# Splitting the prefix stores of `sum_messages` and `sum_strands` into parts and pacing them against the row gathers

A Trainium2 kernel in raw Bass, reviewed for correctness before it was run.

## The reference

~~~python
import numpy as np
import jax
import jax.numpy as jnp
def _softmax(x, axis=-1):
    return jax.nn.softmax(x, axis=axis)
def _gelu(x):
    return jax.nn.gelu(x, approximate=True)
def _silu(x):
    return jax.nn.silu(x)
def _sigmoid(x):
    return jax.nn.sigmoid(x)
def _layernorm(x, axis=-1, eps=1e-05):
    m = jnp.mean(x, axis=axis, keepdims=True)
    v = jnp.var(x, axis=axis, keepdims=True)
    return (x - m) / jnp.sqrt(v + eps)
def _scatter_add(tgt, idx, src, axis=0):
    return tgt.at[idx].add(src)
def _segment_sum(src, seg, n):
    return jax.ops.segment_sum(src, seg, n)
kernel_name = 'mk_gnn_resnorm_d4_gnn_r8_66ef4c'
def setup_inputs(seed: int=0):
    np.random.seed(seed)
    _w = jnp.asarray
    def _rec_inputs():
        import jax
        import jax.numpy as jnp
        _gk = jax.random.key(seed)
        x = -8.776e-05 + 1 * jax.random.normal(jax.random.fold_in(_gk, 1), (6250, 128), jnp.float32)
        src = jax.random.randint(jax.random.fold_in(_gk, 2), (100000,), 0, 6250, jnp.int32)
        dst = jax.random.randint(jax.random.fold_in(_gk, 3), (100000,), 0, 6250, jnp.int32)
        _o = jnp.argsort(dst, stable=True)
        src = src[_o]
        dst = dst[_o]
        edge_type_32 = jax.random.randint(jax.random.fold_in(_gk, 13), (100000,), 0, 32, jnp.int32)
        edge_weight = jax.random.uniform(jax.random.fold_in(_gk, 14), (100000,), jnp.float32, 0.0, 0.999998)
        return (x, src, dst, edge_type_32, edge_weight)
    x, src, dst, edge_type_32, edge_weight = _rec_inputs()
    def _L0_gnn_setup():
        import jax, jax.numpy as jnp
        import numpy as np
        N = 5000
        E = 80000
        IN = 128
        H = 4
        C = 32
        key = jax.random.key(seed)
        ks = jax.random.split(key, 5)
        x = jax.random.normal(ks[0], (N, IN), dtype=jnp.float32)
        edge_index = jax.random.randint(ks[1], (2, E), 0, N, dtype=jnp.int64)
        W_lin = jax.random.normal(ks[2], (IN, H * C), dtype=jnp.float32) * 0.05
        b_lin = jnp.zeros((H * C,), dtype=jnp.float32)
        W_att = jax.random.normal(ks[3], (2 * H * C, H), dtype=jnp.float32) * 0.05
        b_att = jnp.zeros((H,), dtype=jnp.float32)
        return {'x': x, 'edge_index': edge_index, 'W_lin': W_lin, 'b_lin': b_lin, 'W_att': W_att, 'b_att': b_att}
    _L0_gnn_all = _L0_gnn_setup()
    _L0_gnn_in = {k: v for k, v in _L0_gnn_all.items() if k in ('W_lin', 'b_lin', 'W_att', 'b_att')}
    del _L0_gnn_all
    def _L1_gnn_setup():
        import jax, jax.numpy as jnp
        import numpy as np
        EPS = 0.0
        key = jax.random.key(seed)
        kx, ke, kw, k1, k2 = jax.random.split(key, 5)
        N, E, D, H = (12500, 75000, 128, 128)
        x = jax.random.normal(kx, (N, D), dtype=jnp.float32)
        edge_index = jax.random.randint(ke, (2, E), 0, N, dtype=jnp.int64)
        edge_weight = jax.random.uniform(kw, (E,), dtype=jnp.float32)
        W1 = jax.random.normal(k1, (D, H), dtype=jnp.float32) * (1.0 / np.sqrt(D))
        b1 = jnp.zeros((H,), dtype=jnp.float32)
        W2 = jax.random.normal(k2, (H, D), dtype=jnp.float32) * (1.0 / np.sqrt(H))
        b2 = jnp.zeros((D,), dtype=jnp.float32)
        return {'x': x, 'edge_index': edge_index, 'edge_weight': edge_weight, 'W1': W1, 'b1': b1, 'W2': W2, 'b2': b2}
    _L1_gnn_all = _L1_gnn_setup()
    _L1_gnn_in = {k: v for k, v in _L1_gnn_all.items() if k in ('W1', 'b1', 'W2', 'b2')}
    del _L1_gnn_all
    def _L2_gnn_setup():
        import jax, jax.numpy as jnp
        import numpy as np
        N = 3750
        E = 120000
        DIN = 128
        DOUT = 128
        R = 32
        NUM_RULES = 100
        ACTIVE = 4
        EPS = 1e-05
        key = jax.random.key(seed)
        ks = jax.random.split(key, 10)
        x = jax.random.normal(ks[0], (N, DIN), jnp.float32)
        src = jax.random.randint(ks[1], (E,), 0, N)
        dst = jax.random.randint(ks[2], (E,), 0, N)
        edge_type = jax.random.randint(ks[3], (E,), 0, R)
        rule_ids = jax.random.randint(ks[4], (ACTIVE,), 0, NUM_RULES)
        W_r = jax.random.normal(ks[5], (R, DIN, DOUT), jnp.float32) * 0.05
        Wq_w = jax.random.normal(ks[6], (DIN, DOUT), jnp.float32) * 0.05
        Wq_b = jnp.zeros((DOUT,), jnp.float32)
        Wk_w = jax.random.normal(ks[7], (3 * DIN, DOUT), jnp.float32) * 0.05
        Wk_b = jnp.zeros((DOUT,), jnp.float32)
        rule_emb = jax.random.normal(ks[8], (NUM_RULES, DIN), jnp.float32) * 0.05
        bias = jnp.zeros((DOUT,), jnp.float32)
        ln_gamma = jnp.ones((DOUT,), jnp.float32)
        ln_beta = jnp.zeros((DOUT,), jnp.float32)
        return {'x': x, 'W_r': W_r, 'Wq_w': Wq_w, 'Wq_b': Wq_b, 'Wk_w': Wk_w, 'Wk_b': Wk_b, 'rule_emb': rule_emb, 'bias': bias, 'ln_gamma': ln_gamma, 'ln_beta': ln_beta, 'src': src, 'dst': dst, 'edge_type': edge_type, 'rule_ids': rule_ids}
    _L2_gnn_all = _L2_gnn_setup()
    _L2_gnn_in = {k: v for k, v in _L2_gnn_all.items() if k in ('W_r', 'Wq_w', 'Wq_b', 'Wk_w', 'Wk_b', 'rule_emb', 'bias', 'ln_gamma', 'ln_beta', 'rule_ids')}
    del _L2_gnn_all
    def _L3_gnn_setup():
        import jax, jax.numpy as jnp
        import numpy as np
        N = 12500
        E = 200000
        D_IN = 128
        D_OUT = 128
        NEG_SLOPE = 0.2
        ALPHA = 0.2
        key = jax.random.key(seed)
        k1, k2, k3, k4, k5 = jax.random.split(key, 5)
        x = jax.random.normal(k1, (N, D_IN), dtype=jnp.float32)
        edge_index = jax.random.randint(k2, (2, E), 0, N, dtype=jnp.int64)
        W = jax.random.normal(k3, (D_IN, D_OUT), dtype=jnp.float32) / np.sqrt(D_IN)
        a_src = jax.random.normal(k4, (D_OUT,), dtype=jnp.float32) / np.sqrt(D_OUT)
        a_dst = jax.random.normal(k5, (D_OUT,), dtype=jnp.float32) / np.sqrt(D_OUT)
        bias = jnp.zeros((D_OUT,), dtype=jnp.float32)
        return {'x': x, 'edge_index': edge_index, 'W': W, 'a_src': a_src, 'a_dst': a_dst, 'bias': bias}
    _L3_gnn_all = _L3_gnn_setup()
    _L3_gnn_in = {k: v for k, v in _L3_gnn_all.items() if k in ('W', 'a_src', 'a_dst', 'bias')}
    del _L3_gnn_all
    return {'x': x, 'src': src, 'dst': dst, 'edge_type_32': edge_type_32, 'edge_weight': edge_weight, 'L0_gnn_W_lin': _L0_gnn_in['W_lin'], 'L0_gnn_b_lin': _L0_gnn_in['b_lin'], 'L0_gnn_W_att': _L0_gnn_in['W_att'], 'L0_gnn_b_att': _L0_gnn_in['b_att'], 'L1_gnn_W1': _L1_gnn_in['W1'], 'L1_gnn_b1': _L1_gnn_in['b1'], 'L1_gnn_W2': _L1_gnn_in['W2'], 'L1_gnn_b2': _L1_gnn_in['b2'], 'L2_gnn_W_r': _L2_gnn_in['W_r'], 'L2_gnn_Wq_w': _L2_gnn_in['Wq_w'], 'L2_gnn_Wq_b': _L2_gnn_in['Wq_b'], 'L2_gnn_Wk_w': _L2_gnn_in['Wk_w'], 'L2_gnn_Wk_b': _L2_gnn_in['Wk_b'], 'L2_gnn_rule_emb': _L2_gnn_in['rule_emb'], 'L2_gnn_bias': _L2_gnn_in['bias'], 'L2_gnn_ln_gamma': _L2_gnn_in['ln_gamma'], 'L2_gnn_ln_beta': _L2_gnn_in['ln_beta'], 'L2_gnn_rule_ids': _L2_gnn_in['rule_ids'], 'L3_gnn_W': _L3_gnn_in['W'], 'L3_gnn_a_src': _L3_gnn_in['a_src'], 'L3_gnn_a_dst': _L3_gnn_in['a_dst'], 'L3_gnn_bias': _L3_gnn_in['bias']}
def reference(x, src, dst, edge_type_32, edge_weight, L0_gnn_W_lin, L0_gnn_b_lin, L0_gnn_W_att, L0_gnn_b_att, L1_gnn_W1, L1_gnn_b1, L1_gnn_W2, L1_gnn_b2, L2_gnn_W_r, L2_gnn_Wq_w, L2_gnn_Wq_b, L2_gnn_Wk_w, L2_gnn_Wk_b, L2_gnn_rule_emb, L2_gnn_bias, L2_gnn_ln_gamma, L2_gnn_ln_beta, L2_gnn_rule_ids, L3_gnn_W, L3_gnn_a_src, L3_gnn_a_dst, L3_gnn_bias):
    import jax
    import jax.numpy as jnp
    def _L0_gnn_ref(x, edge_index, W_lin, b_lin, W_att, b_att):
        import jax, jax.numpy as jnp
        import numpy as np
        N = 5000
        E = 80000
        IN = 128
        H = 4
        C = 32
        n = x.shape[0]
        row, col = (edge_index[0], edge_index[1])
        xl = x @ W_lin + b_lin
        hc = xl.shape[1]
        s_i = xl @ W_att[:hc]
        s_j = xl @ W_att[hc:]
        alpha = s_i[row] + s_j[col] + b_att
        alpha = jnp.where(alpha >= 0, alpha, 0.2 * alpha)
        amax = jax.ops.segment_max(alpha, row, num_segments=n)
        alpha = jnp.exp(alpha - amax[row])
        asum = jax.ops.segment_sum(alpha, row, num_segments=n)
        alpha = alpha / (asum[row] + 1e-16)
        xh = xl.reshape(n, H, C)
        msg = alpha[:, :, None] * xh[row]
        out = jax.ops.segment_sum(msg, col, num_segments=n)
        deg = jax.ops.segment_sum(jnp.ones((row.shape[0],), xl.dtype), col, num_segments=n)
        out = jnp.where(deg[:, None, None] > 0, out, xh)
        return out.reshape(n, H * C)
    def _L1_gnn_ref(x, edge_index, edge_weight, W1, b1, W2, b2):
        import jax, jax.numpy as jnp
        import numpy as np
        EPS = 0.0
        N = x.shape[0]
        src, dst = (edge_index[0], edge_index[1])
        msg = edge_weight[:, None] * x[src]
        agg = jax.ops.segment_sum(msg, dst, num_segments=N)
        out = (1.0 + EPS) * x + agg
        h = jax.nn.relu(out @ W1 + b1)
        return h @ W2 + b2
    def _L2_gnn_ref(x, W_r, Wq_w, Wq_b, Wk_w, Wk_b, rule_emb, bias, ln_gamma, ln_beta, src, dst, edge_type, rule_ids):
        import jax, jax.numpy as jnp
        import numpy as np
        N = 3750
        E = 120000
        DIN = 128
        DOUT = 128
        R = 32
        NUM_RULES = 100
        ACTIVE = 4
        EPS = 1e-05
        n_nodes, _ = x.shape
        n_rel, _, dout = W_r.shape
        scale = 1.0 / jnp.sqrt(jnp.float32(dout))
        h_R = rule_emb[rule_ids]
        q = (x @ Wq_w + Wq_b)[dst]
        Wk1, Wk2, Wk3 = jnp.split(Wk_w, 3, axis=0)
        h_rel = W_r.mean(axis=-1)
        k_node = x @ Wk1
        k_rel = h_rel @ Wk2
        v_rule = h_R @ Wk3
        k_base = k_node[src] + k_rel[edge_type] + Wk_b
        score_base = jnp.sum(q * k_base, axis=-1)
        scores = (score_base[:, None] + q @ v_rule.T) * scale
        seg = edge_type * n_nodes + dst
        nseg = n_rel * n_nodes
        m = jax.ops.segment_max(scores, seg, num_segments=nseg)
        ex = jnp.exp(scores - m[seg])
        s = jax.ops.segment_sum(ex, seg, num_segments=nseg)
        attn = ex / s[seg]
        attn_mean = attn.mean(axis=-1)
        proj = jnp.einsum('nd,rdo->nro', x, W_r)
        msg = proj[src, edge_type] * attn_mean[:, None]
        out = jax.ops.segment_sum(msg, dst, num_segments=n_nodes) + bias
        mu = out.mean(axis=-1, keepdims=True)
        var = out.var(axis=-1, keepdims=True)
        out = (out - mu) * jax.lax.rsqrt(var + EPS) * ln_gamma + ln_beta
        return jax.nn.relu(out)
    def _L3_gnn_ref(x, edge_index, W, a_src, a_dst, bias):
        import jax, jax.numpy as jnp
        import numpy as np
        N = 12500
        E = 200000
        D_IN = 128
        D_OUT = 128
        NEG_SLOPE = 0.2
        ALPHA = 0.2
        n = x.shape[0]
        loops = jnp.arange(n, dtype=edge_index.dtype)
        src = jnp.concatenate([edge_index[0], loops])
        dst = jnp.concatenate([edge_index[1], loops])
        h = x @ W
        s_src = h @ a_src
        s_dst = h @ a_dst
        e = jax.nn.leaky_relu(s_src[src] + s_dst[dst], NEG_SLOPE)
        m = jax.ops.segment_max(e, dst, num_segments=n)
        ex = jnp.exp(e - m[dst])
        denom = jax.ops.segment_sum(ex, dst, num_segments=n)
        alpha = ex / denom[dst]
        out = jax.ops.segment_sum(h[src] * alpha[:, None], dst, num_segments=n) + bias
        return jax.nn.leaky_relu(out, ALPHA)
    edge_index = jnp.stack([src, dst])
    x = _layernorm(x + _L0_gnn_ref(x, edge_index, L0_gnn_W_lin, L0_gnn_b_lin, L0_gnn_W_att, L0_gnn_b_att), axis=-1)
    x = _layernorm(x + _L1_gnn_ref(x, edge_index, edge_weight, L1_gnn_W1, L1_gnn_b1, L1_gnn_W2, L1_gnn_b2), axis=-1)
    x = _layernorm(x + _L2_gnn_ref(x, L2_gnn_W_r, L2_gnn_Wq_w, L2_gnn_Wq_b, L2_gnn_Wk_w, L2_gnn_Wk_b, L2_gnn_rule_emb, L2_gnn_bias, L2_gnn_ln_gamma, L2_gnn_ln_beta, src, dst, edge_type_32, L2_gnn_rule_ids), axis=-1)
    x = _layernorm(x + _L3_gnn_ref(x, edge_index, L3_gnn_W, L3_gnn_a_src, L3_gnn_a_dst, L3_gnn_bias), axis=-1)
    return x
_drawn_inputs = setup_inputs
def setup_inputs(seed=0):
    import zlib
    import numpy as np
    out = dict(_drawn_inputs(seed))
    spreads = {'L0_gnn_b_lin': (0.0, 0.1),
     'L0_gnn_b_att': (0.0, 0.8),
     'L1_gnn_b1': (0.0, 0.1),
     'L1_gnn_b2': (0.0, 0.1),
     'L2_gnn_Wq_b': (0.0, 0.8),
     'L2_gnn_Wk_b': (0.0, 0.8),
     'L2_gnn_bias': (0.0, 0.1),
     'L2_gnn_ln_gamma': (1.0, 0.2),
     'L2_gnn_ln_beta': (0.0, 0.1),
     'L3_gnn_bias': (0.0, 0.1)}
    factors = {'L2_gnn_rule_emb': 8.0}
    for name, (base, spread) in spreads.items():
        noise = np.random.default_rng([zlib.crc32(name.encode()), seed]).standard_normal(out[name].shape)
        drawn = base * np.exp(spread * noise) if base else spread * noise
        out[name] = jnp.asarray(drawn.astype(out[name].dtype))
    for name, factor in factors.items():
        out[name] = (out[name] * factor).astype(out[name].dtype)
    return out
~~~

## The kernel before

This version passed the check below.

Parts that the change does not touch are left out, as marked.

~~~python
from contextlib import ExitStack
import concourse.bass as bass
from concourse import mybir
P = 128
D = 128
N_NODES = 6250
N_EDGES = 100000
HEADS = 4
TYPES = 32
RULES = 4
NB = 50
NP = P * NB
NREAL = N_NODES // NB
NC = 784
EP = P * NC
EFULL = N_EDGES // NC
EREST = N_EDGES - EFULL * NC
U = 8
STEPS = NC // (2 * U)
PAD_NODE = NP - 1
WIDE = 1024
ROWS = EP // WIDE
RFULL = N_EDGES // WIDE
RREST = N_EDGES - RFULL * WIDE
KEY0 = 864
ABOVE = 7000
HIGH, MID = 18, 13
TALLY = 16
MAGIC = 12582912.0
BIG = 1.0e38
ROW0 = D + 3 * HEADS
QROW = D + TYPES + RULES
ALU = mybir.AluOpType
ACT = mybir.ActivationFunctionType
# ... lines 35 to 37 left out
AX = mybir.AxisListType.X
class Space:
# ... lines 40 to 44 left out
    def __exit__(self, *a):
        if self.sems and a[0] is None:
            self.nc.clear_and_free_semaphores(self.sems)
            self.nc.all_engine_barrier()
        return self.ctx.__exit__(*a)
    def sb(self, name, shape, dt=F32):
        return self.ctx.enter_context(self.nc.sbuf_tensor(f"{self.name}_{name}", shape, dt))
    def ps(self, name, shape, dt=F32):
        return self.ctx.enter_context(self.nc.psum_tensor(f"{self.name}_{name}", shape, dt))
    def sem(self, name):
        self.sems.append(self.nc.alloc_semaphore(f"{self.name}_{name}"))
# ... lines 56 to 100 left out
def halves(ap, block, flip):
    x = ap.rearrange("p (n b) -> p n b", b=block)
    half = block // 2
    if flip and block > 2:
        return x[:, :, 0:half], x[:, :, ::-1][:, :, 0:half]
    return x[:, :, 0:half], x[:, :, half:block]
# ... lines 107 to 124 left out
class Network:
    def __init__(self, nc, s, g, keys, pay=None):
# ... lines 127 to 134 left out
        self.steps = network_steps()
        self.stages = sum(k in ("flip", "straight") for k, _, _ in self.steps)
        self.turns = len(self.steps) - self.stages
        self.result = len(self.steps) % 2
# ... lines 139 to 279 left out
def sort_by_source(nc, g, a, wide, keys, rows, sjn, raw, counts, starts, orders, src_s, at_dst):
    W8 = D + 2 * HEADS
    groups = [list(range(b, min(b + 3, NB))) for b in range(0, NB, 3)]
    with Space(nc, "sa") as s:
# ... lines 284 to 309 left out
        with s.block() as block:
# ... lines 311 to 424 left out
                take(len(groups) - 1)
                act.wait_ge(taken, len(groups))
                c.copy(sjn, rows[:, :, D + HEADS:W8]).then_inc(compact, 1)
                net.on_scalar(act)
            @block.sync
            def _(sp):
                load = [arr[0:RFULL * WIDE].rearrange("(p j) -> p j", j=WIDE) for arr in arrays]
                tail = [arr[RFULL * WIDE:N_EDGES].rearrange("(p j) -> p j", p=1) for arr in arrays]
                for k in range(2):
                    sp.dma_start(wide[0:96, k, :], load[k][0:96]).then_inc(edges, 16)
                sp.wait_ge(ready, 1)
                for k in range(2):
                    sp.dma_start(wide[96:RFULL, k, :], load[k][96:RFULL]).then_inc(edges, 16)
                    sp.dma_start(wide[RFULL:RFULL + 1, k, 0:RREST], tail[k]).then_inc(edges, 16)
                    sp.dma_start(wide[RFULL:RFULL + 1, k, RREST:WIDE], rest[:, RREST:WIDE]).then_inc(padded, 16)
                sp.wait_ge(ready, 3)
                sp.dma_start(w[:, 0:D], a["L0_gnn_W_lin"]).then_inc(weights, 16)
                sp.dma_start(att[:], a["L0_gnn_W_att"].rearrange("(t k) h -> k t h", t=2)).then_inc(weights, 16)
                sp.dma_start(brow[:, 0:D], a["L0_gnn_b_lin"].rearrange("(o n) -> o n", o=1)).then_inc(weights, 16)
                sp.dma_start(bcol[:], a["L0_gnn_b_lin"].rearrange("(k o) -> k o", o=1)).then_inc(weights, 16)
                sp.dma_start(battr[:, 0:HEADS], a["L0_gnn_b_att"].rearrange("(o n) -> o n", o=1)).then_inc(weights, 16)
                for k in range(2):
                    by_row = arrays[k][0:EFULL * NC].rearrange("(p j) -> p j", j=NC)
                    for lo, hi in ((0, 112), (112, EFULL)):
                        sp.dma_start(raw[lo:hi, k, :], by_row[lo:hi]).then_inc(plain, 16)
                    sp.dma_start(raw[EFULL:EFULL + 1, k, 0:EREST], arrays[k][EFULL * NC:N_EDGES].rearrange("(p j) -> p j", p=1)).then_inc(plain, 16)
                for k in range(2, 4):
                    out = (lambda ap: ap.bitcast(F32)) if k == 3 else (lambda ap: ap)
                    sp.dma_start(out(wide[0:96, k, :]), load[k][0:96]).then_inc(other, 16)
                    sp.dma_start(out(wide[96:RFULL, k, :]), load[k][96:RFULL]).then_inc(other, 16)
                    sp.dma_start(out(wide[RFULL:RFULL + 1, k, 0:RREST]), tail[k]).then_inc(other, 16)
                sp.wait_ge(ready, 4)
                for buf, n in zs:
                    flat = buf[0:EP, :].rearrange("(p j) w -> p (j w)", j=NC)
                    for at in range(0, NC * n, U * QROW):
                        size = min(U * QROW, NC * n - at)
                        sp.dma_start(flat[:, at:at + size], g.zero[:, 0:size]).then_inc(filled, 16)
                sp.wait_ge(compact, 1)
                sp.dma_start(by_nodes(g.scores0), sjn).then_inc(sjs, 16)
                sp.dma_start(by_nodes(g.scores_i), rows[:, :, D:D + HEADS]).then_inc(sis, 16)
                sp.wait_ge(net.ranked, 2 * net.stages)
                sp.dma_start(g.sorted_a.rearrange("(p j) -> p j", j=WIDE), keys[net.result][0:ROWS, :].bitcast(I32)).then_inc(kept, 16)
                sp.wait_ge(kept, 16)
                sp.dma_start(back[:], g.sorted_a.rearrange("(p j) -> p j", j=NC)).then_inc(fetched, 16)
                sp.wait_ge(sjs, 16)
                sp.wait_ge(sis, 16)
                sp.wait_ge(other, 16 * 6)
                sp.wait_ge(plain, 16 * 6)
                sp.wait_ge(filled, 16 * sum(-(-NC * n // (U * QROW)) for _, n in zs))
def sort_by_target(nc, g, a, wide, keys, pay, at_dst, sj, got, rows, orders, sent):
    with Space(nc, "sd") as s:
        tmp = s.sb("tmp", [P, WIDE], I32)
        back = s.sb("back", [P, NC], I32)
        part = s.sb("part", [P, NC], I32)
        nothing, rowed = s.sb("nothing", [1, W3]), s.sem("rowed")
        net = Network(nc, s, g, keys, pay)
        vs, ready, kept, fetched, filled = (s.sem(n) for n in ("vs", "ready", "kept", "fetched", "filled"))
        with s.block() as block:
            @block.gpsimd
            def _(pool):
                for k, table in enumerate((g.spread_s, g.spread_0)):
                    for b in range(NB):
                        nc.gpsimd.indirect_dma_start(out=table, out_offset=bass.IndirectOffsetOnAxis(ap=orders[k].start_i[:, b:b + 1], axis=0),
                                                     in_=rows[:, b, D + k * HEADS:D + (k + 1) * HEADS], in_offset=None).then_inc(sent[k], 16)
                fetch_columns(nc, g, at_dst, sj, got, 0, BESIDE)
            @block.vector
            def _(eng):
                v = nc.vector
                chain = Chain(eng, vs)
                v.memset(nothing[:, 0:D], 0.0)
                v.memset(nothing[:, D:D + 1], -BIG)
                v.memset(nothing[:, D + 1:W3], 0.0)
                v.memset(g.src[:, NC:], 0.0).then_inc(ready, 1)
                v.memset(g.dst[:, NC:], 0.0)
                chain(v.tensor_scalar(tmp[:], wide[:, 2, :], MID, None, ALU.logical_shift_left))
                chain(v.tensor_tensor(wide[:, 0, :], wide[:, 0, :], tmp[:], ALU.bitwise_or))
                pack(v, chain, keys[0][:], wide[:, 1, :], wide[:, 0, :], tmp[:], g.signs[:, 0:1])
                net.on_vector(eng, lambda t: None)
                eng.wait_ge(fetched, 16 * 2)
                chain(v.tensor_scalar(part[:], back[:], (1 << MID) - 1, None, ALU.bitwise_and))
                chain(v.tensor_copy(g.src[:, 0:NC], part[:]))
                chain(v.tensor_scalar(part[:], back[:], MID, TYPES - 1, ALU.logical_shift_right, ALU.bitwise_and))
                chain(v.tensor_copy(g.type[:], part[:]))
                chain(v.tensor_scalar(part[:], back[:], HIGH, None, ALU.logical_shift_right))
                v.tensor_scalar(g.dst[:, 0:NC], part[:], -float(KEY0), None, ALU.add)
            @block.tensor
            def _(pe):
                net.on_tensor(pe, lambda t: None)
            @block.scalar
            def _(act):
                net.on_scalar(act)
            @block.sync
            def _(sp):
                sp.wait_ge(ready, 1)
                sp.dma_start(g.prefix[EP:EP + 1, :], g.zero[0:1, 0:D]).then_inc(rowed, 16)
                sp.dma_start(g.prefix[EP + 1:, :].rearrange("(p c) f -> p (c f)", c=STRANDS), g.zero[:, 0:STRANDS * D]).then_inc(rowed, 16)
                sp.dma_start(g.prefix3[EP:EP + 1, :], nothing[:]).then_inc(rowed, 16)
                sp.dma_start(g.prefix3[EP + 1:, :], g.zero[:, 0:W3]).then_inc(rowed, 16)
                sp.dma_start(g.stats[EP:EP + 1, :], g.zero[0:1, 0:8]).then_inc(rowed, 16)
                sp.dma_start(g.stats[EP + 1:, :], g.zero[:, 0:8]).then_inc(rowed, 16)
                flat = g.spread_q[0:EP, :].rearrange("(p j) w -> p (j w)", j=NC)
                for i in range(NC // U):
                    sp.dma_start(flat[:, i * U * QROW:(i + 1) * U * QROW], g.zero[:]).then_inc(filled, 16)
                sp.wait_ge(net.ranked, 2 * net.stages)
                sp.dma_start(g.sorted_d.rearrange("(p j) -> p j", j=WIDE), keys[net.result][0:ROWS, :].bitcast(I32)).then_inc(kept, 16)
                sp.wait_ge(net.paid, 2 * net.stages)
                sp.dma_start(g.sorted_w.rearrange("(p j) -> p j", j=WIDE), pay[net.result][0:ROWS, :]).then_inc(kept, 16)
                sp.wait_ge(kept, 16 * 2)
                sp.dma_start(back[:], g.sorted_d.rearrange("(p j) -> p j", j=NC)).then_inc(fetched, 16)
                sp.dma_start(g.weight[:], g.sorted_w.rearrange("(p j) -> p j", j=NC)).then_inc(fetched, 16)
                sp.wait_ge(filled, 16 * (NC // U))
                sp.wait_ge(rowed, 16 * 6)
                sp.wait_ge(fetched, 16 * 2)
class Order:
    def __init__(self, s, name, by_strand=False):
        self.keep = s.sb(name + "keep", [P, NC])
        self.full = s.sb(name + "full", [P, P])
        self.some = s.sb(name + "some", [P, NB])
        self.lead_i = s.sb(name + "leadi", [P, 1], I32)
        if by_strand:
            self.strand_i = s.sb(name + "strandi", [P, STRANDS], I32)
            self.strand_full = s.sb(name + "strandfull", [P, STRANDS * P])
        self.end_i = s.sb(name + "endi", [P, NB], I32)
        self.start_i = s.sb(name + "starti", [P, NB], I32)
WIDTH, RING, ACCS = 16, 6, 2
BATCHES = [(lo, lo + WIDTH) for lo in range(0, NC - WIDTH, WIDTH)] + [(NC - WIDTH, NC - WIDTH // 2), (NC - WIDTH // 2, NC)]
class Aside:
    def indices(self, v, chain, g, idx):
        return v.tensor_copy(idx[:], g.src[:, 0:NC])
    def psum(self, s):
        pass
    def on_vector(self, eng, chain, k):
        pass
    def on_scalar(self, act, k):
        pass
    def on_pool(self, pool, k):
        pass
    def on_tensor(self, pe):
        pass
def sum_messages(nc, name, g, order, table, prefix, width, weigh, aside):
    with Space(nc, name) as s:
        rows = s.sb("rows", [P, RING, WIDTH, width])
        msg = s.sb("msg", [P, WIDTH, D])
        wide = weigh.wide
        acc = s.sb("acc", [P, ACCS, WIDTH, wide])
        idx = s.sb("idx", [P, NC], I32)
        aside.psum(s)
        ys, us, es, weighed, summed = s.sem("ys"), s.sem("us"), s.sem("es"), s.sem("weighed"), s.sem("summed")
        indexed = s.sem("indexed")
        got = [s.sem(f"got{r}") for r in range(RING)]
        stored = [s.sem(f"sto{r}") for r in range(ACCS)]
        w = weigh(nc, s, us, es, weighed, order, rows, msg, acc)
        def landed(k):
            return 16 * sum(hi - lo for lo, hi in BATCHES[k % RING:k + 1:RING])
        def sum_before(k, u):
            if u:
                return acc[:, k % ACCS, u - 1]
            return acc[:, (k - 1) % ACCS, BATCHES[k - 1][1] - BATCHES[k - 1][0] - 1] if k else acc[:, ACCS - 1, WIDTH - 1]
        with s.block() as block:
            @block.vector
            def _(eng):
                v = nc.vector
                chain = Chain(eng, ys)
                aside.indices(v, chain, g, idx).then_inc(indexed, 1)
                chain(v.memset(acc[:, ACCS - 1], 0.0))
                w.start(chain)
                for k, (lo, hi) in enumerate(BATCHES):
                    c = k % ACCS
                    aside.on_vector(eng, chain, k)
                    eng.wait_ge(got[k % RING], landed(k))
                    if k >= ACCS:
                        eng.wait_ge(stored[c], (k // ACCS) * 16)
                    if lo:
                        eng.wait_ge(summed, lo)
                    w.weigh(eng, chain, k, lo, hi, sum_before(k, 0))
                    for u in range(hi - lo):
                        if lo + u:
                            eng.wait_ge(summed, lo + u)
                        v.scalar_tensor_tensor(acc[:, c, u, 0:D], sum_before(k, u)[:, 0:D], w.factor(k, lo, u), msg[:, u],
                                               ALU.mult, ALU.add).then_inc(summed, 1)
                eng.wait_ge(summed, NC)
                v.tensor_copy(g.tail[:, 0], sum_before(len(BATCHES), 0)[:, 0:D])
                w.end(sum_before(len(BATCHES), 0))
            @block.tensor
            def _(pe):
                aside.on_tensor(pe)
            @block.scalar
            def _(act):
                for k, (lo, hi) in enumerate(BATCHES):
                    aside.on_scalar(act, k)
                    w.on_scalar(act, k, hi - lo)
            @block.gpsimd
            def _(pool):
                pool.wait_ge(indexed, 1)
                for k, (lo, hi) in enumerate(BATCHES):
                    aside.on_pool(pool, k)
                    if k >= RING:
                        hold(pool, weighed, k - RING + 1)
                    for u in range(hi - lo):
                        nc.gpsimd.indirect_dma_start(out=rows[:, k % RING, u, :], out_offset=None, in_=table,
                                                     in_offset=bass.IndirectOffsetOnAxis(ap=idx[:, lo + u:lo + u + 1], axis=0)).then_inc(got[k % RING], 16)
            @block.sync
            def _(sp):
                out = prefix[0:EP].rearrange("(p j) f -> p (j f)", j=NC)
                for k, (lo, hi) in enumerate(BATCHES):
                    sp.wait_ge(summed, hi)
                    sp.dma_start(out[:, lo * wide:hi * wide], acc[:, k % ACCS, 0:hi - lo].rearrange("p u f -> p (u f)")).then_inc(stored[k % ACCS], 16)
                for r in range(ACCS):
                    sp.wait_ge(stored[r], 16 * len(range(r, len(BATCHES), ACCS)))
class Online3:
    wide = D + 2
    def __init__(self, sd, ends):
        self.sd, self.ends = sd, ends
    def end(self, last):
        self.v.tensor_copy(self.ends, last[:, D:D + 2])
    def __call__(self, nc, s, us, es, weighed, order, rows, msg, acc):
        self.nc, self.us, self.es, self.acc = nc, us, es, acc
        self.rows, self.msg, self.v, self.order, self.weighed = rows, msg, nc.vector, order, weighed
        self.gap = s.sb("gap", [P, NC])
        self.most = s.sb("most", [P, NC + 1])
        self.e, self.old = s.sb("e", [P, WIDTH]), s.sb("old", [P, WIDTH])
        self.d = s.sb("d", [P, 2, 2, WIDTH])
        self.x = s.sb("xx", [P, 2, 2, WIDTH])
        return self
    def start(self, chain):
        v = self.v
        chain.add(v.memset(self.most[:, 0:1], -BIG))
        chain(v.tensor_scalar(self.gap[:], self.order.keep[:], BIG, -BIG, ALU.mult, ALU.add))
    def factor(self, k, lo, u):
        return self.x[:, k % 2, 0, u:u + 1]
    def weigh(self, eng, chain, k, lo, hi, before):
        n, h = hi - lo, k % 2
        v, e, old, d, x = self.v, self.e[:, 0:n], self.old[:, 0:n], self.d[:, h, :, 0:n], self.x[:, h, :, 0:n]
        rows, out, gap, most = self.rows[:, k % RING, 0:n], self.acc[:, k % ACCS, 0:n], self.gap[:, lo:hi], self.most[:, 1 + lo:1 + hi]
        chain(v.tensor_tensor(e, rows[:, :, D], self.sd[:, lo:hi], ALU.add))
        chain(v.scalar_tensor_tensor(e, e, 0.2, e, ALU.mult, ALU.max))
        chain(v.tensor_tensor_scan(most, gap, e, self.most[:, lo:lo + 1], ALU.add, ALU.max))
        chain.add(v.tensor_tensor(d[:, 1], e, most, ALU.subtract))
        chain(v.tensor_tensor(old, gap, self.most[:, lo:hi], ALU.add))
        v.tensor_tensor(d[:, 0], old, most, ALU.subtract).then_inc(self.us, 1)
        chain.add(v.tensor_copy(out[:, :, D], most))
        eng.wait_ge(self.es, k + 1)
        v.tensor_tensor(self.msg[:, 0:n], rows[:, :, 0:D], bc_last(x[:, 1], D), ALU.mult).then_inc(self.weighed, 1)
        chain.add(v.tensor_tensor_scan(out[:, :, D + 1], x[:, 0], x[:, 1], before[:, D + 1:D + 2], ALU.mult, ALU.add))
        eng.wait_ge(self.weighed, k + 1)
    def on_scalar(self, eng, k, n):
        eng.wait_ge(self.us, k + 1)
        self.nc.scalar.activation(self.x[:, k % 2, :, 0:n], self.d[:, k % 2, :, 0:n], ACT.Exp).then_inc(self.es, 1)
STRANDS = 4
STRIDE = NC // STRANDS
ABREAST = WIDTH // STRANDS
TURNS = [(lo, lo + ABREAST) for lo in range(0, STRIDE - ABREAST, ABREAST)] + [(STRIDE - ABREAST, STRIDE - ABREAST // 2), (STRIDE - ABREAST // 2, STRIDE)]
def strands(ap, lo, hi):
    return ap.rearrange("p (c j) -> p c j", c=STRANDS)[:, :, lo:hi]
def by_step(ap):
    return ap.rearrange("p (c j) -> p j c", c=STRANDS)
def by_strand(ap):
    return ap.rearrange("p (c u) f -> p c u f", c=STRANDS)
def sum_strands(nc, name, g, order, table, prefix, width, weigh, aside):
    with Space(nc, name) as s:
        rows = s.sb("rows", [P, RING, WIDTH, width])
        msg = s.sb("msg", [P, WIDTH, D])
        acc = s.sb("acc", [P, ACCS, WIDTH, D])
        keep, kept = s.ps("keep", [P, STRIDE, STRANDS]), s.ps("kept", [P, STRANDS, D])
        idx = s.sb("idx", [P, NC], I32)
        aside.psum(s)
        ys, us, es, weighed, summed = s.sem("ys"), s.sem("us"), s.sem("es"), s.sem("weighed"), s.sem("summed")
        indexed = s.sem("indexed")
        got = [s.sem(f"got{r}") for r in range(RING)]
        stored = [s.sem(f"sto{r}") for r in range(ACCS)]
        w = weigh(nc, s, us, es, weighed, rows, msg)
        def sums(k):
            lo, hi = TURNS[k]
            return by_strand(acc[:, k % ACCS, 0:STRANDS * (hi - lo)])
        with s.block() as block:
            @block.vector
            def _(eng):
                v = nc.vector
                chain = Chain(eng, ys)
                aside.indices(v, chain, g, idx).then_inc(indexed, 1)
                chain.add(v.memset(acc[:, ACCS - 1], 0.0))
                chain(v.tensor_copy(keep[:], by_step(order.keep[:])))
                last = by_strand(acc[:, ACCS - 1])[:, :, ABREAST - 1]
                for k, (lo, hi) in enumerate(TURNS):
                    aside.on_vector(eng, chain, k)
                    eng.wait_ge(got[k % RING], 16 * STRANDS * sum(b - a for a, b in TURNS[k % RING:k + 1:RING]))
                    if k >= ACCS:
                        eng.wait_ge(stored[k % ACCS], (k // ACCS) * 16)
                    if lo:
                        eng.wait_ge(summed, lo)
                    w.weigh(eng, chain, k, lo, hi)
                    for u in range(hi - lo):
                        if lo + u:
                            eng.wait_ge(summed, lo + u)
                        here = sums(k)[:, :, u]
                        chain(v.tensor_tensor(kept[:], last, bc_last(keep[:, lo + u], D), ALU.mult))
                        v.tensor_tensor(here, kept[:], by_strand(msg[:, 0:STRANDS * (hi - lo)])[:, :, u], ALU.add).then_inc(summed, 1)
                        last = here
                eng.wait_ge(summed, STRIDE)
                v.tensor_copy(g.tail[:], last)
            @block.tensor
            def _(pe):
                aside.on_tensor(pe)
            @block.scalar
            def _(act):
                for k, (lo, hi) in enumerate(TURNS):
                    aside.on_scalar(act, k)
                    w.on_scalar(act, k, STRANDS * (hi - lo))
            @block.gpsimd
            def _(pool):
                pool.wait_ge(indexed, 1)
                for k, (lo, hi) in enumerate(TURNS):
                    aside.on_pool(pool, k)
                    if k >= RING:
                        hold(pool, weighed, k - RING + 1)
                    for u in range(hi - lo):
                        for c in range(STRANDS):
                            j = c * STRIDE + lo + u
                            nc.gpsimd.indirect_dma_start(out=rows[:, k % RING, c * (hi - lo) + u, :], out_offset=None, in_=table,
                                                         in_offset=bass.IndirectOffsetOnAxis(ap=idx[:, j:j + 1], axis=0)).then_inc(got[k % RING], 16)
            @block.sync
            def _(sp):
                out = prefix[0:EP].rearrange("(p c j) f -> p c (j f)", c=STRANDS, j=STRIDE)
                for k, (lo, hi) in enumerate(TURNS):
                    sp.wait_ge(summed, hi)
                    sp.dma_start(out[:, :, lo * D:hi * D], sums(k).rearrange("p c u f -> p c (u f)")).then_inc(stored[k % ACCS], 16)
                for r in range(ACCS):
                    sp.wait_ge(stored[r], 16 * len(range(r, len(TURNS), ACCS)))
class Weighed:
    def on_scalar(self, act, k, n):
        pass
    def __init__(self, weight):
        self.weight = weight
    def __call__(self, nc, s, us, es, weighed, rows, msg):
        self.rows, self.msg, self.v, self.weighed = rows, msg, nc.vector, weighed
        self.factors = s.ps("factors", [P, STRIDE, STRANDS])
        return self
    def weigh(self, eng, chain, k, lo, hi):
        n = STRANDS * (hi - lo)
        if k == 0:
            chain(self.v.tensor_copy(self.factors[:], by_step(self.weight)))
        rows, msg = by_strand(self.rows[:, k % RING, 0:n, 0:D]), by_strand(self.msg[:, 0:n])
        factor, half = self.factors[:, lo:hi].rearrange("p j c -> p c j"), STRANDS // 2
        chain.add(self.v.tensor_tensor(msg[:, 0:half], rows[:, 0:half], bc_last3(factor[:, 0:half], D), ALU.mult))
        self.v.tensor_tensor(msg[:, half:], rows[:, half:], bc_last3(factor[:, half:], D), ALU.mult).then_inc(self.weighed, 1)
        chain.until()
        eng.wait_ge(self.weighed, k + 1)
class Attended0(Weighed):
    def __init__(self, sj):
        self.sj = sj
    def __call__(self, nc, s, us, es, weighed, rows, msg):
        self.nc, self.us, self.es = nc, us, es
        self.a = s.sb("a", [P, 2, WIDTH, HEADS])
        self.b = s.sb("b", [P, 2, WIDTH, HEADS])
        self.share = s.ps("share", [P, 2, WIDTH, HEADS])
        self.rows, self.msg, self.v, self.weighed = rows, msg, nc.vector, weighed
        return self
    def weigh(self, eng, chain, k, lo, hi):
        n = STRANDS * (hi - lo)
        v, a, b, rows, half = self.v, self.a[:, k % 2, 0:n], self.b[:, k % 2, 0:n], self.rows[:, k % RING, 0:n], n // 2
        sj = self.sj.rearrange("p w (c j) -> p c j w", c=STRANDS)[:, :, lo:hi]
        chain(v.tensor_tensor(by_strand(a), by_strand(rows[:, :, D:D + 4]), sj, ALU.add))
        chain(v.scalar_tensor_tensor(b, a, 0.2, a, ALU.mult, ALU.max))
        v.tensor_tensor(a, b, rows[:, :, D + 4:D + 8], ALU.subtract).then_inc(self.us, 1)
        eng.wait_ge(self.es, k + 1)
        share = self.share[:, k % 2, 0:n]
        chain(v.tensor_tensor(share, b, rows[:, :, D + 8:D + 12], ALU.mult))
        def weigh(c):
            return v.tensor_tensor(self.msg[:, c].rearrange("p u (w f) -> p (u w) f", w=HEADS),
                                   rows[:, c, 0:D].rearrange("p u (w f) -> p u w f", w=HEADS), bc_last3(share[:, c], D // HEADS), ALU.mult)
        chain.add(weigh(slice(0, half)))
        weigh(slice(half, n)).then_inc(self.weighed, 1)
        chain.until()
        eng.wait_ge(self.weighed, k + 1)
    def on_scalar(self, eng, k, n):
        eng.wait_ge(self.us, k + 1)
        self.nc.scalar.activation(self.b[:, k % 2, 0:n], self.a[:, k % 2, 0:n], ACT.Exp).then_inc(self.es, 1)
class StrandEnds:
    def __init__(self, nc, s, g, order):
        self.nc, self.g, self.order = nc, g, order
        self.run, self.lead, self.own = s.sb("srun", [P, NC]), s.sb("slead", [P, STRANDS]), s.sb("sown", [P, STRANDS])
        self.full, self.ps = s.sb("sfull", [P, STRANDS]), s.ps("sps", [P, P, STRANDS])
        self.gone, self.spread = s.sem("sgone"), s.sem("sspread")
    def on_vector(self, eng, chain):
        v, g, keep, run, lead, own = self.nc.vector, self.g, self.order.keep[:], self.run, self.lead, self.own
        v.tensor_reduce(self.full[:], strands(keep, 0, STRIDE), AX, ALU.min).then_inc(self.gone, 1)
        for c in range(STRANDS):
            lo, hi = c * STRIDE, (c + 1) * STRIDE
            chain.add(v.memset(run[:, lo:lo + 1], float(lo)))
            chain.add(v.tensor_tensor_scan(run[:, lo + 1:hi], keep[:, lo + 1:hi], keep[:, lo + 1:hi], 1.0, ALU.mult, ALU.min))
            chain.add(v.tensor_scalar(own[:, c:c + 1], g.part[:], float(STRANDS), float(EP + 1 + c), ALU.mult, ALU.add))
        chain.until()
        chain(v.tensor_reduce(lead[:], strands(run[:], 0, STRIDE), AX, ALU.add))
        chain(v.scalar_tensor_tensor(lead[:], g.part[:].to_broadcast([P, STRANDS]), float(NC), lead[:], ALU.mult, ALU.add))
        chain(v.tensor_tensor(lead[:], lead[:], own[:], ALU.subtract))
        chain(v.tensor_tensor(lead[:], lead[:], strands(keep, 0, 1)[:, :, 0], ALU.mult))
        chain(v.tensor_tensor(lead[:], lead[:], own[:], ALU.add))
        chain(v.tensor_copy(self.order.strand_i[:], lead[:]))
        eng.wait_ge(self.spread, 1)
        chain(v.tensor_copy(self.order.strand_full[:], self.ps[:].rearrange("p q c -> p (q c)")))
    def on_tensor(self, pe):
        pe.wait_ge(self.gone, 1)
        for c in range(STRANDS):
            mm = self.nc.tensor.matmul(self.ps[:, :, c], self.full[:, c:c + 1].to_broadcast([P, P]), self.g.ident[:], start=True, stop=True)
        mm.then_inc(self.spread, 1)
def load_weights(nc, name, pairs):
    with Space(nc, name) as s:
        ld = s.sem("ld")
        with s.block() as block:
            @block.sync
            def _(sp):
                for dst, src in pairs:
                    sp.dma_start(dst, src).then_inc(ld, 16)
                sp.wait_ge(ld, 16 * len(pairs))
def row_bc(a):
    return a.rearrange("(o n) -> o n", o=1).broadcast_to([P, a.shape[0]])
def xcol(t, b):
    return t[:, bass.ds(b, 1), :].rearrange("p o f -> p (o f)")
def store_rows(nc, name, pairs):
    load_weights(nc, name, pairs)
def by_nodes(table):
    return table.rearrange("(p b) w -> p b w", b=NB)
GROUP = 4
GROUPS = [list(range(b, min(b + GROUP, NB))) for b in range(0, NB, GROUP)]
ROOTS = [4, 9, len(GROUPS) - 1]
WALL = QROW + D
W3 = D + 2
def span(group):
    return slice(group[0], group[-1] + 1)
class Completion:
    def __init__(self, nc, s, g, order, prefix, width, ps):
        self.nc, self.g, self.order, self.prefix = nc, g, order, prefix
        self.ps, self.row, self.shifted = ps, s.sb("leadrow", [P, width]), s.sb("shifted", [P, P])
        self.turned, self.moved, self.back = s.sem("cturned"), s.sem("cmoved"), s.sem("cback")
        self.lead, self.fixed, self.sent, self.cleared = s.sem("clead"), s.sem("cfixed"), s.sem("csent"), s.sem("ccleared")
    def on_pool(self, pool):
        where = self.order.lead_i
        self.nc.gpsimd.indirect_dma_start(out=self.row[:], out_offset=None, in_=self.prefix,
                                          in_offset=bass.IndirectOffsetOnAxis(ap=where[:, 0:1], axis=0)).then_inc(self.lead, 16)
        pool.wait_ge(self.fixed, 1)
        self.nc.gpsimd.indirect_dma_start(out=self.prefix, out_offset=bass.IndirectOffsetOnAxis(ap=where[:, 0:1], axis=0),
                                          in_=self.row[:], in_offset=None).then_inc(self.sent, 16)
        pool.wait_ge(self.sent, 16)
    def on_tensor(self, pe):
        self.nc.tensor.transpose(self.ps[:, 0], self.g.tail[:, 0], self.g.ident[:]).then_inc(self.turned, 1)
        pe.wait_ge(self.moved, 1)
        self.nc.tensor.transpose(self.ps[:, 1], self.shifted[:], self.g.ident[:]).then_inc(self.back, 1)
    def on_vector(self, eng):
        v = self.nc.vector
        v.memset(self.shifted[:, 0:1], 0.0).then_inc(self.cleared, 1)
        eng.wait_ge(self.cleared, 1)
        eng.wait_ge(self.turned, 1)
        v.tensor_tensor_scan(self.shifted[:, 1:P], self.order.full[:, 0:P - 1], self.ps[:, 0, 0:P - 1], 0.0, ALU.mult, ALU.add).then_inc(self.moved, 1)
        eng.wait_ge(self.lead, 16)
        eng.wait_ge(self.back, 1)
        v.scalar_tensor_tensor(self.row[:], self.ps[:, 1], self.order.keep[:, 0:1], self.row[:], ALU.mult, ALU.add).then_inc(self.fixed, 1)
class StrandCompletion:
    def __init__(self, nc, s, g, order, prefix, ps, back):
        self.nc, self.g, self.order, self.prefix = nc, g, order, prefix
        self.ps, self.back, self.row, self.shifted = ps, back, s.sb("leadrow", [P, STRANDS, D]), s.sb("shifted", [P, P, STRANDS])
        self.turned, self.moved, self.returned = s.sem("cturned"), s.sem("cmoved"), s.sem("cback")
        self.lead, self.fixed, self.sent, self.cleared = s.sem("clead"), s.sem("cfixed"), s.sem("csent"), s.sem("ccleared")
    def on_pool(self, pool):
        where = self.order.strand_i
        for c in range(STRANDS):
            self.nc.gpsimd.indirect_dma_start(out=self.row[:, c, :], out_offset=None, in_=self.prefix,
                                              in_offset=bass.IndirectOffsetOnAxis(ap=where[:, c:c + 1], axis=0)).then_inc(self.lead, 16)
# ... lines 892 to 1565 left out
FETCHED = [0, 320, 640, 728, 768, NC]
BESIDE = FETCHED[2]
# ... lines 1568 to 2028 left out
def kernel_body(nc, a, out, layers=4):
    with Space(nc, "g") as s:
        g, O = Shared(), Shared()
        def dram(name, shape, dt=F32):
            return nc.dram_tensor(name, shape, dt, kind="Internal").ap()
# ... lines 2034 to 2070 left out
_INS = ['x', 'src', 'dst', 'edge_type_32', 'edge_weight', 'L0_gnn_W_lin', 'L0_gnn_b_lin', 'L0_gnn_W_att', 'L0_gnn_b_att',
# ... lines 2072 to 2074 left out
LAYERS = 4
def kernel(**inputs):
# ... lines 2077 to 2082 left out
    for name in _INS:
        arr = _np.ascontiguousarray(inputs[name])
        arrays[f"in_{name}_dram"] = arr
        args[name] = nc.dram_tensor(f"in_{name}_dram", arr.shape, _mybir.dt.from_np(arr.dtype), kind="ExternalInput").ap()
    out = nc.dram_tensor("out_0_dram", (N_NODES, D), F32, kind="ExternalOutput").ap()
# ... lines 2088 to 2091 left out
~~~

## The change

Each batch of running sums used to leave for DRAM as one large store, which competes with the row gathers for the same DMA engines. The change cuts every store into four parts: by step in `sum_messages` (`PARTS`) and by strand in `sum_strands`. Every part after the first is released only once a matching share of the gathers two batches ahead has landed, so stores and gathers interleave. In `sum_messages` the first part may also leave before the whole batch is summed.

~~~diff
--- before.py
+++ after.py
@@ -560,8 +560,9 @@
     def on_pool(self, pool, k):
         pass
     def on_tensor(self, pe):
         pass
+PARTS = 4
 def sum_messages(nc, name, g, order, table, prefix, width, weigh, aside):
     with Space(nc, name) as s:
         rows = s.sb("rows", [P, RING, WIDTH, width])
         msg = s.sb("msg", [P, WIDTH, D])
@@ -592,9 +593,9 @@
                     c = k % ACCS
                     aside.on_vector(eng, chain, k)
                     eng.wait_ge(got[k % RING], landed(k))
                     if k >= ACCS:
-                        eng.wait_ge(stored[c], (k // ACCS) * 16)
+                        eng.wait_ge(stored[c], (k // ACCS) * 16 * PARTS)
                     if lo:
                         eng.wait_ge(summed, lo)
                     w.weigh(eng, chain, k, lo, hi, sum_before(k, 0))
                     for u in range(hi - lo):
@@ -626,12 +627,17 @@
             @block.sync
             def _(sp):
                 out = prefix[0:EP].rearrange("(p j) f -> p (j f)", j=NC)
                 for k, (lo, hi) in enumerate(BATCHES):
-                    sp.wait_ge(summed, hi)
-                    sp.dma_start(out[:, lo * wide:hi * wide], acc[:, k % ACCS, 0:hi - lo].rearrange("p u f -> p (u f)")).then_inc(stored[k % ACCS], 16)
+                    n = (hi - lo) // PARTS
+                    for q in range(PARTS):
+                        if q and k + 2 < len(BATCHES):
+                            sp.wait_ge(got[(k + 2) % RING], landed(k + 2) - 16 * (PARTS - q) * (BATCHES[k + 2][1] - BATCHES[k + 2][0]) // PARTS)
+                        sp.wait_ge(summed, lo + (q + 1) * n)
+                        sp.dma_start(out[:, (lo + q * n) * wide:(lo + (q + 1) * n) * wide],
+                                     acc[:, k % ACCS, q * n:(q + 1) * n].rearrange("p u f -> p (u f)")).then_inc(stored[k % ACCS], 16)
                 for r in range(ACCS):
-                    sp.wait_ge(stored[r], 16 * len(range(r, len(BATCHES), ACCS)))
+                    sp.wait_ge(stored[r], 16 * PARTS * len(range(r, len(BATCHES), ACCS)))
 class Online3:
     wide = D + 2
     def __init__(self, sd, ends):
         self.sd, self.ends = sd, ends
@@ -708,9 +714,9 @@
                 for k, (lo, hi) in enumerate(TURNS):
                     aside.on_vector(eng, chain, k)
                     eng.wait_ge(got[k % RING], 16 * STRANDS * sum(b - a for a, b in TURNS[k % RING:k + 1:RING]))
                     if k >= ACCS:
-                        eng.wait_ge(stored[k % ACCS], (k // ACCS) * 16)
+                        eng.wait_ge(stored[k % ACCS], (k // ACCS) * 16 * STRANDS)
                     if lo:
                         eng.wait_ge(summed, lo)
                     w.weigh(eng, chain, k, lo, hi)
                     for u in range(hi - lo):
@@ -746,11 +752,15 @@
             def _(sp):
                 out = prefix[0:EP].rearrange("(p c j) f -> p c (j f)", c=STRANDS, j=STRIDE)
                 for k, (lo, hi) in enumerate(TURNS):
                     sp.wait_ge(summed, hi)
-                    sp.dma_start(out[:, :, lo * D:hi * D], sums(k).rearrange("p c u f -> p c (u f)")).then_inc(stored[k % ACCS], 16)
+                    for c in range(STRANDS):
+                        if c and k + 2 < len(TURNS):
+                            sp.wait_ge(got[(k + 2) % RING], 16 * (STRANDS * sum(b - a for a, b in TURNS[(k + 2) % RING:k + 2:RING])
+                                                                  + c * (TURNS[k + 2][1] - TURNS[k + 2][0])))
+                        sp.dma_start(out[:, c, lo * D:hi * D], sums(k)[:, c].rearrange("p u f -> p (u f)")).then_inc(stored[k % ACCS], 16)
                 for r in range(ACCS):
-                    sp.wait_ge(stored[r], 16 * len(range(r, len(TURNS), ACCS)))
+                    sp.wait_ge(stored[r], 16 * STRANDS * len(range(r, len(TURNS), ACCS)))
 class Weighed:
     def on_scalar(self, act, k, n):
         pass
     def __init__(self, weight):
~~~

## The check

The check is the build for the chip, then a run in the instruction-level simulator with its race detector on. The run must end, and the outputs must be finite and agree with the reference within bounds. The ways it can end:

A. it passes
B. a data race: two accesses to the same memory (SBUF, PSUM or DRAM) that nothing orders, a PSUM bank conflict among them
C. a semaphore race: a wait that different increments can meet, or an increment or clear that is not ordered with a wait and can change what the wait sees
D. deadlock or hang: instructions wait on each other for ever, whether the build finds the cycle, the simulator stops, or the run times out
E. NaN or inf turns up in an output or on the way
F. wrong values: finite, but they differ from the reference by more than the check allows
G. a read of memory that was never written or still holds another tile's data, or an access out of bounds
H. the build refuses the kernel: no space, an operand or instruction that the hardware rules do not allow, or a check of the builder such as low-precision accumulation
I. the chip stops the program with an error

## The review, before the run

**Shapes and batch sizes.** `BATCHES` has 48 batches of 16 steps and two of 8, so `n = (hi - lo) // PARTS` is 4 or 2 with no remainder. The four column ranges from `(lo + q * n) * wide` tile the old range exactly. `TURNS` has 48 turns of 4 steps and two of 2. `sums(k)[:, c]` gives `[P, u, D]`, which matches `out[:, c, lo * D:hi * D]`. Safe.

**`stored` counts.** Each batch now adds 64 to its slot's semaphore. Vector waits `(k // ACCS) * 16 * PARTS`, which at k=2 is 64 and at k=4 is 128, covering exactly the earlier batches in that slot. The final waits are 25·64 = 1600 per slot. The next stores on a slot need sums that vector makes after this wait, so only the full total can meet it. The strand version has the same arithmetic with `STRANDS`. Safe.

**`acc` read early.** Part q waits `summed >= lo + (q + 1) * n`, the completion of the last step it stores. In `Online3` columns D and D+1 are written by `tensor_copy` and a scan through `chain.add`, without `summed`. Both precede the first step on the vector queue. The version before already relied on a later vector completion to cover them, as with the `nothing` memsets and `ready`. Nothing weakens here.

**DRAM.** Parts cover disjoint columns of `prefix`. Stores of neighbouring batches already overlapped in time.

**Deadlock.** Store k now waits on gathers of batch k+2. Pool issues those after `hold(pool, weighed, k - RING + 1)`, which for batch k+2 is a count of k-3. An aside on Pool at k+2 can need at most vector's `aside.on_vector` at k+2, because vector then waits for those gathers. That point follows batch k+1, which needs only store k-1. The chain steps back one batch at a time to batches 0 and 1, which have no `stored` wait. The guard `k + 2 < len(BATCHES)` handles the end. No cycle.

**`got` between laps.** The next use of `got[(k + 2) % RING]` is batch k+8, held until batch k+2 is weighed. Vector weighs batch k+2 only after all parts of store k have landed, so after SP's waits. A later lap cannot meet these waits, and clearing at the end of the Space follows the block.

**`got` within a batch: least trusted.** Before, the visible wait on this semaphore was vector's `landed(k)`, the total of every gather issued in that slot so far. Only the full set can meet it.

SP now waits at fractions. For k=0 the target is `got[2]`: batch 2 issues 16 indirect gathers, each adding 16, for a total of 256. The waits are 256 - 192 = 64, then 128 and 192. All 16 gathers may be in flight, and Pool waits for none of them between issues. In `sum_strands` the thresholds are `c * 4` gathers of 16, again 64, 128 and 192.

Nothing makes 64 mean the first four gathers. The Trainium skill's "DMA: Bandwidth & Descriptors" says that transfers through the same engine or queue are not ordered in completion. It also says that an intermediate count shared by several transfers in flight does not identify which have landed. Four finished gathers, or partial shares of all sixteen, can reach 64.

SP reads no gathered rows after the wait, so values and memory safety do not depend on it. It is still a wait that different increments can satisfy, on a path where a detector may demand a determined set. It passes only if the detector treats one Pool queue's transfers as completing in order. No visible line elsewhere waits on part of an unordered DMA group, so the old kernel's pass does not show that this is accepted.

**Numerics and build.** Arithmetic and allocations are unchanged, and the added instructions are ordinary waits and plain stores.

Chances: A 0.33, B 0.03, C 0.57, D 0.03, E 0.005, F 0.01, G 0.005, H 0.015, I 0.005.

Forecast: C

## The result

The version failed with a semaphore race.

~~~text
SemaphoreRace: SP (I-13154) waits for semaphore $115 l0z_got2 >= 64, which can be met by Pool (I-10807) (incremented it to 16), Pool (I-10810) (incremented it to 32), Pool (I-10813) (incremented it to 48), Pool (I-10816) (incremented it to 64) and also by Pool (I-10843) (incremented it to 208), Pool (I-10846) (incremented it to 224), Pool (I-10849) (incremented it to 240), Pool (I-10852) (incremented it to 256): on hardware the wait may pass after either.
~~~

## The repair

A later version passed the same check. Against the failing version:

~~~diff
--- before.py
+++ after.py
@@ -555,19 +555,18 @@
         pass
     def on_vector(self, eng, chain, k):
         pass
     def on_scalar(self, act, k):
         pass
     def on_pool(self, pool, k):
         pass
     def on_tensor(self, pe):
         pass
-PARTS = 4
 def sum_messages(nc, name, g, order, table, prefix, width, weigh, aside):
     with Space(nc, name) as s:
         rows = s.sb("rows", [P, RING, WIDTH, width])
         msg = s.sb("msg", [P, WIDTH, D])
         wide = weigh.wide
         acc = s.sb("acc", [P, ACCS, WIDTH, wide])
         idx = s.sb("idx", [P, NC], I32)
         aside.psum(s)
         ys, us, es, weighed, summed = s.sem("ys"), s.sem("us"), s.sem("es"), s.sem("weighed"), s.sem("summed")
@@ -588,19 +587,19 @@
                 chain = Chain(eng, ys)
                 aside.indices(v, chain, g, idx).then_inc(indexed, 1)
                 chain(v.memset(acc[:, ACCS - 1], 0.0))
                 w.start(chain)
                 for k, (lo, hi) in enumerate(BATCHES):
                     c = k % ACCS
                     aside.on_vector(eng, chain, k)
                     eng.wait_ge(got[k % RING], landed(k))
                     if k >= ACCS:
-                        eng.wait_ge(stored[c], (k // ACCS) * 16 * PARTS)
+                        eng.wait_ge(stored[c], (k // ACCS) * 16)
                     if lo:
                         eng.wait_ge(summed, lo)
                     w.weigh(eng, chain, k, lo, hi, sum_before(k, 0))
                     for u in range(hi - lo):
                         if lo + u:
                             eng.wait_ge(summed, lo + u)
                         v.scalar_tensor_tensor(acc[:, c, u, 0:D], sum_before(k, u)[:, 0:D], w.factor(k, lo, u), msg[:, u],
                                                ALU.mult, ALU.add).then_inc(summed, 1)
                 eng.wait_ge(summed, NC)
@@ -622,27 +621,22 @@
                     if k >= RING:
                         hold(pool, weighed, k - RING + 1)
                     for u in range(hi - lo):
                         nc.gpsimd.indirect_dma_start(out=rows[:, k % RING, u, :], out_offset=None, in_=table,
                                                      in_offset=bass.IndirectOffsetOnAxis(ap=idx[:, lo + u:lo + u + 1], axis=0)).then_inc(got[k % RING], 16)
             @block.sync
             def _(sp):
                 out = prefix[0:EP].rearrange("(p j) f -> p (j f)", j=NC)
                 for k, (lo, hi) in enumerate(BATCHES):
-                    n = (hi - lo) // PARTS
-                    for q in range(PARTS):
-                        if q and k + 2 < len(BATCHES):
-                            sp.wait_ge(got[(k + 2) % RING], landed(k + 2) - 16 * (PARTS - q) * (BATCHES[k + 2][1] - BATCHES[k + 2][0]) // PARTS)
-                        sp.wait_ge(summed, lo + (q + 1) * n)
-                        sp.dma_start(out[:, (lo + q * n) * wide:(lo + (q + 1) * n) * wide],
-                                     acc[:, k % ACCS, q * n:(q + 1) * n].rearrange("p u f -> p (u f)")).then_inc(stored[k % ACCS], 16)
+                    sp.wait_ge(summed, hi)
+                    sp.dma_start(out[:, lo * wide:hi * wide], acc[:, k % ACCS, 0:hi - lo].rearrange("p u f -> p (u f)")).then_inc(stored[k % ACCS], 16)
                 for r in range(ACCS):
-                    sp.wait_ge(stored[r], 16 * PARTS * len(range(r, len(BATCHES), ACCS)))
+                    sp.wait_ge(stored[r], 16 * len(range(r, len(BATCHES), ACCS)))
 class Online3:
     wide = D + 2
     def __init__(self, sd, ends):
         self.sd, self.ends = sd, ends
     def end(self, last):
         self.v.tensor_copy(self.ends, last[:, D:D + 2])
     def __call__(self, nc, s, us, es, weighed, order, rows, msg, acc):
         self.nc, self.us, self.es, self.acc = nc, us, es, acc
         self.rows, self.msg, self.v, self.order, self.weighed = rows, msg, nc.vector, order, weighed
@@ -709,19 +703,19 @@
                 chain = Chain(eng, ys)
                 aside.indices(v, chain, g, idx).then_inc(indexed, 1)
                 chain.add(v.memset(acc[:, ACCS - 1], 0.0))
                 chain(v.tensor_copy(keep[:], by_step(order.keep[:])))
                 last = by_strand(acc[:, ACCS - 1])[:, :, ABREAST - 1]
                 for k, (lo, hi) in enumerate(TURNS):
                     aside.on_vector(eng, chain, k)
                     eng.wait_ge(got[k % RING], 16 * STRANDS * sum(b - a for a, b in TURNS[k % RING:k + 1:RING]))
                     if k >= ACCS:
-                        eng.wait_ge(stored[k % ACCS], (k // ACCS) * 16 * STRANDS)
+                        eng.wait_ge(stored[k % ACCS], 16 * sum(b - a for a, b in TURNS[k % ACCS:k:ACCS]))
                     if lo:
                         eng.wait_ge(summed, lo)
                     w.weigh(eng, chain, k, lo, hi)
                     for u in range(hi - lo):
                         if lo + u:
                             eng.wait_ge(summed, lo + u)
                         here = sums(k)[:, :, u]
                         chain(v.tensor_tensor(kept[:], last, bc_last(keep[:, lo + u], D), ALU.mult))
                         v.tensor_tensor(here, kept[:], by_strand(msg[:, 0:STRANDS * (hi - lo)])[:, :, u], ALU.add).then_inc(summed, 1)
@@ -746,26 +740,23 @@
                     for u in range(hi - lo):
                         for c in range(STRANDS):
                             j = c * STRIDE + lo + u
                             nc.gpsimd.indirect_dma_start(out=rows[:, k % RING, c * (hi - lo) + u, :], out_offset=None, in_=table,
                                                          in_offset=bass.IndirectOffsetOnAxis(ap=idx[:, j:j + 1], axis=0)).then_inc(got[k % RING], 16)
             @block.sync
             def _(sp):
                 out = prefix[0:EP].rearrange("(p c j) f -> p c (j f)", c=STRANDS, j=STRIDE)
                 for k, (lo, hi) in enumerate(TURNS):
-                    sp.wait_ge(summed, hi)
-                    for c in range(STRANDS):
-                        if c and k + 2 < len(TURNS):
-                            sp.wait_ge(got[(k + 2) % RING], 16 * (STRANDS * sum(b - a for a, b in TURNS[(k + 2) % RING:k + 2:RING])
-                                                                  + c * (TURNS[k + 2][1] - TURNS[k + 2][0])))
-                        sp.dma_start(out[:, c, lo * D:hi * D], sums(k)[:, c].rearrange("p u f -> p (u f)")).then_inc(stored[k % ACCS], 16)
+                    for u in range(hi - lo):
+                        sp.wait_ge(summed, lo + u + 1)
+                        sp.dma_start(out[:, :, (lo + u) * D:(lo + u + 1) * D], sums(k)[:, :, u]).then_inc(stored[k % ACCS], 16)
                 for r in range(ACCS):
-                    sp.wait_ge(stored[r], 16 * STRANDS * len(range(r, len(TURNS), ACCS)))
+                    sp.wait_ge(stored[r], 16 * sum(b - a for a, b in TURNS[r::ACCS]))
 class Weighed:
     def on_scalar(self, act, k, n):
         pass
     def __init__(self, weight):
         self.weight = weight
     def __call__(self, nc, s, us, es, weighed, rows, msg):
         self.rows, self.msg, self.v, self.weighed = rows, msg, nc.vector, weighed
         self.factors = s.ps("factors", [P, STRIDE, STRANDS])
         return self
~~~

## Which parts matter

Each of these was run through the same check:

- the repair without its part at lines 564 to 564 (from `PARTS = 4`) of the failing version: passed the check
- the repair without its part at lines 718 to 718 (from `eng.wait_ge(stored[k % ACCS], (k // ACCS) * 16 * STRANDS)`) of the failing version: passed the check
- only the part of the repair at lines 597 to 597 (from `eng.wait_ge(stored[c], (k // ACCS) * 16 * PARTS)`) of the failing version: failed with a semaphore race, as before
- only the part of the repair at lines 631 to 639 (from `n = (hi - lo) // PARTS`) of the failing version: failed with a semaphore race, as before
- only the part of the repair at lines 718 to 718 (from `eng.wait_ge(stored[k % ACCS], (k // ACCS) * 16 * STRANDS)`) of the failing version: failed with a semaphore race, as before
- only the part of the repair at lines 755 to 762 (from `sp.wait_ge(summed, hi)`) of the failing version: failed with a semaphore race, as before

## Why

The fault is a set of pacing waits that SP makes on the gather semaphores. In `sum_strands` the wait is under `if c and k + 2 < len(TURNS):`, and in `sum_messages` it is under `if q and k + 2 < len(BATCHES):`. Both wait for a fraction of a group of gathers that are in flight together.

For k=0 both forms wait on `got[2]`. In `sum_strands` with c=1 the sum over earlier laps is empty, so the target is 16 · (0 + 1 · 4) = 64. In `sum_messages` with q=1 the target is 256 - 16 · 3 · 16 // 4 = 64. Later laps of the same slot start from 256, so on `got[2]` only k=0 yields 64.

Pool issues 16 indirect gathers for batch 2, each with `.then_inc(got[k % RING], 16)`, and waits for nothing between them. The instruction numbers in the message fit this. I-10807 to I-10852 in steps of three is sixteen instructions, raising the count from 16 to 256.

In issue order the first four bring the count to 64. Since nothing orders their completion, the last four (208 to 256) could land first and also bring it to 64. The message lists these two groups. Vector's wait on the same semaphore is for the whole sum, so only the full set can meet it.

`l0z` is probably the layer 0 use of `sum_strands`. The `__call__` of `Attended0` takes the arguments `sum_strands` passes, but the line that calls it is left out above.

The repair removes both pacing waits, in its parts at lines 631 to 639 and 755 to 762. The runs show that both functions were faulty:

- With only 631 to 639, `sum_messages` has no pacing waits left, and a semaphore race remains. The mismatch with the unrepaired line 597 would leave Vector waiting for 64 when 16 arrive. That is a hang and not a race, so the race lies in `sum_strands`.
- With only 755 to 762, `sum_strands` is exactly the form it has in the passing run without line 718. The race that remains therefore lies in `sum_messages`. Its message is not shown, but the fractional `got` waits are the visible cause there.

This is a cure: the wait that different gathers could meet is gone. Nothing that guards data was lost, because SP does not read the gathered `rows` in these functions.

Other lines are bookkeeping or idle:

- Line 564, `PARTS = 4`, is left as an unused name by the rest of the repair, and the repair passes without its removal.
- Line 718 is equivalent. There are 48 turns of 4 steps and then two of 2, so at k=48 and k=49 both forms give 24 · 64 = 1536. They agree for every earlier k too, and the repair passes without that part.
- Line 597 does not cure the race alone. By arithmetic it must accompany 631 to 639, because each batch again adds 16 to `stored` and not 64. The pair without it is not run.

Splitting the stores is not in itself the fault. The repaired `sum_strands` still splits each turn's store, now by step, behind `sp.wait_ge(summed, lo + u + 1)`, and passes. The smallest repair the evidence suggests is to delete the two `if` blocks with their `got` waits and keep the four parts and their counts (not run). Whether the split in `sum_messages` would pass without its pacing waits is not settled, since the repair returned it to one store per batch.

## On a chip

The early pass can happen on hardware: the Trainium skill's page "DMA: Bandwidth & Descriptors" says transfers on one queue are not ordered in completion and that an intermediate count does not show which have landed. In this code the harm looks confined to timing, because SP stores `acc`, which the `summed` waits guard, and never reads the gathered `rows`. No chip run is shown.

## The review in hindsight

The review named the cause and chose the right letter. The step that decided it was taking one target and its group together: "Nothing makes 64 mean the first four gathers", with 16 gathers of 16 in flight and Pool waiting for none of them between issues. The tool reported exactly this wait, `got2 >= 64`, with the first four and the last four gathers as rival ways to meet it.

It worked out the thresholds for both functions, and the part runs show that each function raced on its own. It also separated the fractional waits from Vector's `landed(k)`, which only the full set can meet. Setting aside the fact that SP reads no gathered rows kept it from dismissing the wait as harmless.

The 0.33 left on a pass rested on one open question, whether the detector takes one Pool queue's transfers as completing in order. The run answers that it does not. The clearances of `stored` and the deadlock chain are not contradicted by the result, though a run that ended in a race does not show that no hang lay behind it.

## What to carry to other kernels

When a change adds a wait on a DMA semaphore, add up every increment that can have been issued on it before the wait passes, and compare that total with the target. A target below the total may be met by different transfers, even if all come from one queue in program order and the waiter never touches their data. Check whether the wait can be for the full group, with no later transfer on that semaphore yet issued, or whether it can use a count that one engine raises in order, as the passing repair does with `summed`. Check each function that received the same pattern, because fixing one here left the other failing.
